# A change to a kernel

A Trainium2 kernel in Tile for eight cores. Each change is traced through the code before it is run; then its result is given, and at the end why.

## The kernel

This version passes the check below.

~~~python
import numpy as np
import ml_dtypes
from concourse import bass, mybir
AF = mybir.ActivationFunctionType
ALU = mybir.AluOpType
AX = mybir.AxisListType
ET = mybir.EngineType
BF = mybir.dt.bfloat16
FH = mybir.dt.float16
F32 = mybir.dt.float32
P = 128
NH = 8
DH = 16
NEG = -1e30
GRP = [list(range(8))]
def input_shard_spec():
    return {
        "x": (("core_a", "core_b"), None, None),
        "ctx_1024": (("core_a", "core_b"), None, None),
    }
def _const_f():
    i = np.arange(P)
    cols = [
        np.eye(P),
        (i[:, None] <= i[None, :]) * 1.0,
        (i[:, None] > i[None, :]) * -1.0,
        ((i[:, None] // DH) % 4 == np.arange(4)[None, :]) * 0.25,
        np.repeat(np.arange(8)[None, :], P, 0),
    ]
    return np.concatenate(cols, axis=1).astype(np.float32)
def _const_a():
    i = np.arange(P)
    cols = [
        np.where(i[:, None] <= i[None, :], 0.0, NEG),
        np.repeat((i[:, None] // DH == np.arange(NH)[None, :]) * 0.25, DH + 1, axis=1),
    ]
    return np.concatenate(cols, axis=1).astype(ml_dtypes.bfloat16)
def _const_b():
    o = np.zeros((40, NH, P))
    s = np.zeros((40, NH, P))
    for h in range(NH):
        o[h, h] = 1.0
        o[32 + h, h] = 1.0
        s[h, h] = -1.0
    e = np.zeros((40, 8))
    e[:8, :8] = -np.eye(8)
    fb = np.zeros((40, 2))
    fb[:, 0] = NEG
    return np.concatenate([o.reshape(40, -1), s.reshape(40, -1), e, fb], axis=1).astype(ml_dtypes.bfloat16)
def kernel(tc, ins, outs):
    nc = tc.nc
    out = outs[0]
    blob_f = nc.inline_tensor(_const_f(), name="blob_f")
    blob_a = nc.inline_tensor(_const_a(), name="blob_a")
    blob_b = nc.inline_tensor(_const_b(), name="blob_b")
    V, S, G, T = nc.vector, nc.scalar, nc.gpsimd, nc.tensor
    order = tc.manual_schedule(engines={ET.PE, ET.DVE, ET.Activation, ET.Pool, ET.SP})
    with tc.sbuf_pool(name="sb", bufs=1) as sb, tc.psum_pool(name="pa", bufs=1) as pa, order:
        def t(shape, dt, name):
            return sb.tile(shape, dt, name=name)
        X2 = t([P, 2, P], BF, "X2")
        C2 = t([P, 2, P], BF, "C2")
        CF = t([P, blob_f.shape[1]], F32, "CF")
        CA = t([P, blob_a.shape[1]], BF, "CA")
        CB = t([40, blob_b.shape[1]], BF, "CB")
        W = t([16, 3, P], BF, "W")
        gb = t([1, 16], BF, "gb")
        w1 = t([P, 8, 512], BF, "w1")
        w2 = t([P, 8, 4, P], BF, "w2")
        lns = t([1, P], BF, "lns")
        gg = t([1, 2], BF, "gg")
        sw = t([P, 8], BF, "sw")
        swb = t([1, 8], BF, "swb")
        b1 = t([P, 8, 512], BF, "b1")
        b2 = t([P, 8, P], BF, "b2")
        Ib = t([P, P], BF, "Ib")
        Ih = t([P, P], FH, "Ih")
        zb = t([P, 512], BF, "zb")
        on = t([P, P], BF, "on")
        onf = t([8, P], F32, "onf")
        If, Uf, Lf = CF[:, 0:128], CF[:, 128:256], CF[:, 256:384]
        HM = CF[:, 384:388]
        iota = CF[:, 388:396]
        MT = CA[:, 0:128]
        BD = CA[:, 128:264]
        Ones40 = CB[:, 0:1024]
        nSel = CB[:, 1024:2048]
        nI = CB[:, 2048:2056]
        FB = CB[0:8, 2056:2058]
        Ahl = t([40, P], BF, "Ahl")
        Mb = t([40, P], BF, "Mb")
        vO = t([P, 8, DH + 1], FH, "vO")
        vP = t([P, 8, DH + 1], BF, "vP")
        chalf = t([P, 2], F32, "chalf")
        ce = t([P, 8], F32, "ce")
        S.preload_act_table(AF.Softplus)
        nc.sync.dma_start(out=X2[:], in_=ins["x"][0].rearrange("(j p) d -> p j d", p=P))
        nc.scalar.dma_start(out=C2[:], in_=ins["ctx_1024"][0].rearrange("(j p) d -> p j d", p=P))
        G.dma_start(out=W[0:8], in_=ins["L0_xattn_igate_w"].rearrange("h (a d) -> h a d", a=3))
        G.dma_start(out=W[8:16], in_=ins["L0_xattn_fgate_w"].rearrange("h (a d) -> h a d", a=3))
        V.memset(zb[:], 0.0)
        V.memset(on[:], 1.0)
        V.memset(Ahl[:], 0.0)
        V.memset(Mb[:], 0.0)
        V.memset(chalf[:], -0.5)
        V.memset(ce[:], float(np.e))
        V.memset(onf[:], 1.0)
        V.memset(vO[:, :, DH:DH + 1], 1.0)
        V.memzero(b1[:])
        V.memzero(b2[:])
        rV = V.snap(V.partition_id() % 2)
        G.affine_select(out=Ib[:], in_=zb[:, 0:P], pattern=[[-1, P]], compare_op=ALU.not_equal, fill=1.0,
                        base=0, channel_multiplier=1)
        G.dma_start(out=gb[:, 0:8], in_=ins["L0_xattn_igate_b"][:].unsqueeze(0))
        G.dma_start(out=gb[:, 8:16], in_=ins["L0_xattn_fgate_b"][:].unsqueeze(0))
        rG = G.snap(G.partition_id() % 2)
        nc.sync.dma_start(out=CF[:], in_=blob_f[:, :])
        nc.sync.dma_start(out=CA[:], in_=blob_a[:, :])
        nc.sync.dma_start(out=CB[:], in_=blob_b[:, :])
        nc.sync.dma_start(out=w1[:], in_=ins["L0_ffn_w1"].rearrange("e d f -> d e f"))
        nc.sync.dma_start(out=w2[:], in_=ins["L0_ffn_w2"].rearrange("e (p c) d -> p e c d", c=4))
        def sel(tl, r):
            return tl[:, bass.ds(r, 1), :].rearrange("p a d -> p (a d)")
        trash = pa.tile([P, 512], F32, name="trash", tag="b7")
        def fill(n, w=512):
            for _ in range(n):
                T.matmul(trash[:, 0:w], zb[:, 0:P], zb[:, 0:w], start=True, stop=True)
        st = t([P, 2, 6], F32, "st")
        mv = t([P, 2, 2], F32, "mv")
        ve = t([P, 2], F32, "ve")
        rs = t([P, 2], F32, "rs")
        for j in range(2):
            V.bn_stats(st[:, j], X2[:, j])
        for j in range(2):
            V.bn_aggr(mv[:, j], st[:, j])
        V.tensor_scalar(ve[:], mv[:, :, 1], 1e-5, None, op0=ALU.add)
        G.tensor_tensor(rs[:], ve[:], chalf[:], op=ALU.pow)
        trx = pa.tile([P, 2, P], BF, name="trx", tag="b0")
        trc = pa.tile([P, 2, P], BF, name="trc", tag="b1")
        xT = t([P, 2, P], BF, "xT")
        cT = t([P, 2, P], BF, "cT")
        nm = t([16, 1], F32, "nm")
        junk = t([16, P], F32, "junk")
        Wc = t([16, P], BF, "Wc")
        wt = pa.tile([P, 2, 16], F32, name="wt", tag="b2")
        wT = t([P, 2, 16], BF, "wT")
        gq = pa.tile([P, 2, 16], F32, name="gq", tag="b3")
        gc = pa.tile([P, 2, 16], F32, name="gc", tag="b4")
        gcs = t([P, 2, 16], F32, "gcs")
        g = t([P, 2, 16], F32, "g")
        for j in range(2):
            T.transpose(trx[:, j], X2[:, j], Ib[:])
        for j in range(2):
            T.transpose(trc[:, j], C2[:, j], Ib[:])
        S.activation(junk[:], W[:, 0], AF.Identity, scale=-1.0 / P, accum_out=nm[:])
        S.activation(Wc[:], W[:, 0], AF.Identity, bias=nm[:])
        T.matmul(wt[:, 0], Wc[:], Ib[0:16, 0:16], start=True, stop=True)
        T.matmul(wt[:, 1], W[:, 1], Ib[0:16, 0:16], start=True, stop=False)
        T.matmul(wt[:, 1], W[:, 2], Ib[0:16, 0:16], start=False, stop=True)
        V.tensor_copy(out=xT[:], in_=trx[:])
        S.copy(cT[:], trc[:])
        S.copy(wT[:], wt[:])
        for j in range(2):
            T.matmul(gc[:, j], cT[:, j], wT[:, 1], start=True, stop=False)
            T.matmul(gc[:, j], on[0:1, :], gb[:], start=False, stop=True)
        for j in range(2):
            T.matmul(gq[:, j], xT[:, j], wT[:, 0], start=True, stop=True)
        V.tensor_copy(out=gcs[:], in_=gc[:])
        V.scalar_tensor_tensor(g[:, 0], gq[:, 0], rs[:, 0:1], gcs[:, 0], op0=ALU.mult, op1=ALU.add)
        V.scalar_tensor_tensor(g[:, 1], sel(gq, rV), rs[:, bass.ds(rV, 1)], sel(gcs, rV), op0=ALU.mult, op1=ALU.add)
        sp = t([P, 2, 8], F32, "sp")
        S.activation(sp[:], g[:, :, 8:16], AF.Softplus, scale=-1.0)
        S.preload_act_table_set("natural_log_exp_and_others")
        kM = t([P, 4, P], FH, "kM")
        for m in range(4):
            G.tensor_scalar(kM[:, m], sel(cT, rG), HM[:, m:m + 1], 0.0, op0=ALU.mult, op1=ALU.add)
        G.tensor_copy(out=vO[:, :, 0:DH], in_=sel(C2, rG).rearrange("p (h d) -> p h d", h=8))
        V.tensor_copy(out=Ih[:], in_=Ib[:])
        xn = t([P, P], FH, "xn")
        V.tensor_scalar(xn[:], sel(X2, rV), mv[:, bass.ds(rV, 1), 0], rs[:, bass.ds(rV, 1)],
                        op0=ALU.subtract, op1=ALU.mult)
        aP = pa.tile([8, P], F32, name="aP", tag="b2")
        aO = pa.tile([8, P], F32, name="aO", tag="b1")
        T.matmul(aP[:], g[:, 0, 0:8], If, start=True, stop=False)
        T.matmul(aP[:], sp[:, 0], Lf, start=False, stop=True)
        T.matmul(aO[:], g[:, 1, 0:8], If, start=True, stop=False)
        T.matmul(aO[:], sp[:, 1], Uf, start=False, stop=True)
        trq = pa.tile([P, P], FH, name="trq", tag="b0")
        T.transpose(trq[:], xn[:], Ih[:])
        qT = t([P, P], FH, "qT")
        V.tensor_copy(out=qT[:], in_=trq[:])
        AP_ = t([8, 1], F32, "AP_")
        AE = t([8, 1], F32, "AE")
        aOs = t([8, P], F32, "aOs")
        V.reduce_max(out=AP_[:], in_=aP[:], axis=AX.X)
        V.tensor_tensor(AE[:], AP_[:], FB[:, bass.ds(rV, 1)], op=ALU.add)
        V.tensor_copy(out=aOs[:], in_=aO[:])
        V.tensor_tensor_scan(Mb[0:8], aOs[:], aOs[:], AE[:], op0=ALU.max, op1=ALU.max)
        S.copy(Ahl[0:8], aOs[:])
        V.tensor_tensor(Ahl[32:40], aOs[:], Ahl[0:8], op=ALU.subtract)
        dA = t([8, 16], F32, "dA")
        V.tensor_scalar(dA[:, 0:8], If[0:8, 0:8], AP_[:], -1.0, op0=ALU.mult, op1=ALU.mult)
        V.tensor_scalar(dA[:, 8:16], If[0:8, 0:8], AE[:], None, op0=ALU.mult)
        qkp = []
        for hh in range(2):
            qkp.append(pa.tile([P, 4, P], F32, name=f"qk{hh}", tag=f"b{5 + hh}"))
        for m in range(4):
            for hh in range(2):
                ps = slice(64 * hh, 64 * hh + 64)
                T.matmul(qkp[hh][:, m], kM[ps, m], qT[ps, :], start=True, stop=True)
        lds = []
        for hh in range(2):
            ld = pa.tile([P, 4, P], F32, name=f"ld{hh}", tag=f"b{3 + hh}")
            lds.append(ld)
            T.matmul(ld[:], Ib[:], MT.unsqueeze(1).to_broadcast([P, 4, P]), start=True, stop=False)
        for hh in range(2):
            T.matmul(lds[hh][:].rearrange("p h d -> p (h d)"), Ahl[:], Ones40[:, hh * 512:(hh + 1) * 512],
                     start=False, stop=False)
        for hh in range(2):
            for h in range(4):
                T.matmul(lds[hh][:, h], nSel[:, (hh * 4 + h) * P:(hh * 4 + h + 1) * P], Mb[:], start=False, stop=(h == 3))
        zz = pa.tile([P, 16], F32, name="zz", tag="b0")
        T.matmul(zz[:, 0:8], Uf, sp[:, 1], start=True, stop=False)
        T.matmul(zz[:, 0:8], Mb[:], nI, start=False, stop=True)
        T.matmul(zz[:, 8:16], onf[:], dA[:, 8:16], start=True, stop=False)
        T.matmul(zz[:, 8:16], Mb[:], nI, start=False, stop=True)
        eP = pa.tile([P, 8], F32, name="eP", tag="b2")
        T.matmul(eP[:], Lf, sp[:, 0], start=True, stop=False)
        T.matmul(eP[:], If, g[:, 0, 0:8], start=False, stop=False)
        T.matmul(eP[:], onf[:], dA[:, 0:8], start=False, stop=True)
        ew = t([P, 8], F32, "ew")
        ez = t([P, 16], F32, "ez")
        Eb = t([P, 8, P], FH, "Eb")
        Cb = t([P, 8, P], FH, "Cb")
        qks = t([P, 8, P], FH, "qks")
        S.activation(Eb[:, 0:4], lds[0][:], AF.Exp)
        S.activation(ew[:], eP[:], AF.Exp)
        S.activation(Eb[:, 4:8], lds[1][:], AF.Exp)
        S.activation(ez[:], zz[:], AF.Exp)
        V.tensor_copy(out=qks[:, 0:4], in_=qkp[0][:])
        V.tensor_copy(out=qks[:, 4:8], in_=qkp[1][:])
        num = pa.tile([P, 8, DH + 1], F32, name="num", tag="b1")
        stp = pa.tile([P, 136], F32, name="stp", tag="b2")
        stb = t([P, 136], BF, "stb")
        pp = pa.tile([P, 8, DH + 1], F32, name="pp", tag="b0")
        V.tensor_tensor(Cb[:, 0:4], Eb[:, 0:4], qks[:, 0:4], op=ALU.mult)
        G.tensor_tensor(vP[:, :, 0:DH], C2[:, 0].rearrange("p (h d) -> p h d", h=8),
                        ew[:].unsqueeze(2).to_broadcast([P, 8, DH]), op=ALU.mult)
        G.tensor_copy(out=vP[:, :, DH:DH + 1], in_=ew[:].unsqueeze(2))
        V.tensor_tensor(Cb[:, 4:8], Eb[:, 4:8], qks[:, 4:8], op=ALU.mult)
        for h in range(4):
            T.matmul(num[:, h], Cb[:, h], vO[:, h], start=True, stop=True)
        T.matmul(stp[:], C2[:, 0], vP[:].rearrange("p h d -> p (h d)"), start=True, stop=True)
        V.tensor_tensor(stb[:], stp[:], BD, op=ALU.mult)
        for h in range(4, 8):
            T.matmul(num[:, h], Cb[:, h], vO[:, h], start=True, stop=True)
        T.matmul(pp[:].rearrange("p h d -> p (h d)"), qT[:], stb[:], start=True, stop=True)
        G.dma_start(out=gg[:, 0:1], in_=ins["g_xattn"][:].unsqueeze(0))
        G.dma_start(out=gg[:, 1:2], in_=ins["g_ffn"][:].unsqueeze(0))
        G.dma_start(out=lns[:], in_=ins["L0_xattn_ln_scale"][:].unsqueeze(0))
        G.dma_start(out=b1[0:1], in_=ins["L0_ffn_b1"][:].unsqueeze(0))
        G.dma_start(out=b2[0:1], in_=ins["L0_ffn_b2"][:].unsqueeze(0))
        G.dma_start(out=sw[:], in_=ins["L0_ffn_switch_w"][:, :])
        G.dma_start(out=swb[:], in_=ins["L0_ffn_switch_b"][:].unsqueeze(0))
        pw = t([P, 8, DH + 1], F32, "pw")
        em = t([P, 8], F32, "em")
        tot = t([P, 8, DH + 1], F32, "tot")
        dx = t([P, 8], F32, "dx")
        dn = t([P, 8], F32, "dn")
        rn = t([P, 8], F32, "rn")
        hb = t([P, 8, DH], F32, "hb")
        hf = hb[:].rearrange("p h d -> p (h d)")
        den = tot[:, :, DH]
        V.tensor_scalar(em[:], ez[:, 0:8], 1e-6, None, op0=ALU.add)
        V.tensor_tensor(pw[:], pp[:], ez[:, 8:16].unsqueeze(2).to_broadcast([P, 8, DH + 1]), op=ALU.mult)
        V.tensor_tensor(tot[:], num[:], pw[:], op=ALU.add)
        V.scalar_tensor_tensor(dx[:], den, 1e-6, em[:], op0=ALU.add, op1=ALU.max)
        V.scalar_tensor_tensor(dn[:], den, 1e-6, dx[:], op0=ALU.subtract, op1=ALU.max, reverse0=True)
        V.reciprocal(rn[:], dn[:])
        V.tensor_tensor(hb[:], tot[:, :, 0:DH], rn[:].unsqueeze(2).to_broadcast([P, 8, DH]), op=ALU.mult)
        def stats(src, n):
            s6 = t([P, 6], F32, f"s6{n}")
            m2 = t([P, 2], F32, f"m2{n}")
            lv = t([P, 1], F32, f"lv{n}")
            rr = t([P, 1], F32, f"rr{n}")
            V.bn_stats(s6[:], src)
            V.bn_aggr(m2[:], s6[:])
            S.activation(lv[:], m2[:, 1:2], AF.Ln, bias=eps[:])
            S.activation(rr[:], lv[:], AF.Exp, scale=-0.5)
            return m2, rr
        eps = t([P, 1], F32, "eps")
        G.memset(eps[:], 1e-5)
        e2 = t([1, 2], F32, "e2")
        th = t([1, 2], F32, "th")
        grow = t([1, P + 1], F32, "grow")
        gsp = pa.tile([P, P + 1], F32, name="gsp", tag="b2")
        gs = t([P, P + 1], F32, "gs")
        S.activation(e2[:], gg[:], AF.Exp, scale=2.0)
        G.tensor_scalar(e2[:], e2[:], 1.0, 0.0, op0=ALU.add, op1=ALU.add)
        V.reciprocal(e2[:], e2[:])
        G.tensor_scalar(th[:], e2[:], -2.0, 1.0, op0=ALU.mult, op1=ALU.add)
        G.tensor_scalar(grow[:, 0:P], lns[:], th[:, 0:1], 0.0, op0=ALU.mult, op1=ALU.add)
        G.tensor_copy(out=grow[:, P:P + 1], in_=th[:, 1:2])
        T.matmul(gsp[:], onf[0:1, :], grow[:], start=True, stop=True)
        S.copy(gs[:], gsp[:])
        m2, rr = stats(hf, "h")
        hg = t([P, P], F32, "hg")
        x2 = t([P, P], F32, "x2")
        V.scalar_tensor_tensor(hg[:], hf, m2[:, 0:1], gs[:, 0:P], op0=ALU.subtract, op1=ALU.mult)
        V.scalar_tensor_tensor(x2[:], hg[:], rr[:], sel(X2, rV), op0=ALU.mult, op1=ALU.add)
        m3, r3 = stats(x2[:], "x")
        S.preload_act_table(AF.Gelu_apprx_tanh)
        tf = t([P, P], FH, "tf")
        V.tensor_scalar(tf[:], x2[:], m3[:, 0:1], r3[:], op0=ALU.subtract, op1=ALU.mult)
        fill(8)
        hps = {}
        def h_bank(e):
            hps[e] = pa.tile([P, 4, P], F32, name=f"hp{e}", tag=f"b{3 + e % 4}")
            for c in range(4):
                T.matmul(hps[e][:, c], b1[:, e, c::4], on[:], start=True, stop=False)
        trt = pa.tile([P, P], FH, name="trt", tag="b0")
        T.transpose(trt[:], tf[:], Ih[:])
        tT = t([P, P], FH, "tT")
        V.tensor_copy(out=tT[:], in_=trt[:])
        lg = pa.tile([P, 8], F32, name="lg", tag="b1")
        mx8 = t([P, 8], F32, "mx8")
        ix8 = t([P, 8], mybir.dt.uint32, "ix8")
        ixf = t([P, 1], F32, "ixf")
        oh = t([P, 8], F32, "oh")
        dl = t([P, 8], F32, "dl")
        el = t([P, 8], F32, "el")
        se = t([P, 1], F32, "se")
        cf = t([P, 8], F32, "cf")
        lgs = t([P, 8], F32, "lgs")
        ys = [pa.tile([P, 4, P], F32, name=f"y{k}", tag=("b2", "b7")[k]) for k in range(2)]
        ob = t([P, P], BF, "ob")
        ges = {}
        def w1_bank(e):
            for c in range(4):
                T.matmul(hps[e][:, c], b1[:, e, c::4], on[:], start=True, stop=False)
                T.matmul(hps[e][:, c], w1[:, e, c::4], tT[:], start=False, stop=True)
            ge = sb.tile([P, 4, P], BF, name=f"ge{e}", tag="ge", bufs=4)
            ges[e] = ge
            S.activation(ge[:], hps[e][:], AF.Gelu_apprx_tanh)
        def w2_bank(e):
            y = ys[e // 4]
            T.matmul(y[:, e % 4], on[:], b2[:, e], start=True, stop=False)
            for c in range(4):
                T.matmul(y[:, e % 4], ges[e][:, c], w2[:, e, c], start=False, stop=(c == 3))
        state = {"acc": x2}
        def pick(e):
            y = ys[e // 4]
            nacc = ob if e == 7 else t([P, P], F32, f"acc{e}")
            V.scalar_tensor_tensor(nacc[:], y[:, e % 4], cf[:, e:e + 1], state["acc"][:], op0=ALU.mult, op1=ALU.add)
            state["acc"] = nacc
        for e in range(8):
            hps[e] = pa.tile([P, 4, P], F32, name=f"hp{e}", tag=f"b{3 + e % 4}")
            w1_bank(e)
            if e == 0:
                T.matmul(lg[:], tT[:], sw[:], start=True, stop=False)
                T.matmul(lg[:], on[0:1, :], swb[:], start=False, stop=True)
                V.tensor_copy(out=lgs[:], in_=lg[:])
                V.max(out=mx8[:], in_=lgs[:])
                V.max_index(out=ix8[:], in_max=mx8[:], in_values=lgs[:])
                V.tensor_scalar(dl[:], lgs[:], mx8[:, 0:1], None, op0=ALU.subtract)
                G.tensor_tensor(el[:], ce[:], dl[:], op=ALU.pow)
                V.tensor_copy(out=ixf[:], in_=ix8[:, 0:1])
                V.tensor_scalar(oh[:], iota, ixf[:], gs[:, P:P + 1], op0=ALU.is_equal, op1=ALU.mult)
                V.reduce_sum(out=se[:], in_=el[:], axis=AX.X)
                V.reciprocal(se[:], se[:])
                V.tensor_scalar(cf[:], oh[:], se[:], None, op0=ALU.mult)
            if e >= 1:
                w2_bank(e - 1)
                pick(e - 1)
        w2_bank(7)
        pick(7)
        every = t([P, 8, P], BF, "every")
        with tc.collective(replica_groups=GRP, shared_outs=[every[:]], sems=1) as cc:
            (recv,) = cc.sems
            cc.remote_dma_broadcast_einops(every[:], ob[:], remote_sem=recv, repeat="R p f -> S p R f")
            cc.wait_inc(recv, 16, acquire=[every[:]])
        nc.sync.dma_start(out=out[:, :, :].rearrange("b (h p) d -> p (b h) d", p=P), in_=every[:])
~~~

## The check

Each version is built for the chip and then run in the instruction-level simulator with its race detector on. The run must end, and the outputs must be finite and agree with the reference within bounds. A version can fail by a data race, a semaphore race, a deadlock, NaN or inf, wrong values, a read of memory that it has not written, or a refusal by the build. The simulator fills memory that was never written with NaN and refuses most reads of bytes that still belong to an earlier tile. Tile gives a tile its slot at its first write; tiles of one tag take their slots in the order in which the code first writes them, while other ready work may be reordered; a deadlock over slots is found when the kernel is built.

## Change 1, to the kernel above

~~~diff
--- before.py
+++ after.py
@@ -12,129 +12,130 @@
 NH = 8
 DH = 16
 NEG = -1e30
+OFF = -float(2.0 ** 99)
+QS = 16.0
 GRP = [list(range(8))]
 def input_shard_spec():
     return {
         "x": (("core_a", "core_b"), None, None),
         "ctx_1024": (("core_a", "core_b"), None, None),
     }
-def _const_f():
-    i = np.arange(P)
-    cols = [
-        np.eye(P),
-        (i[:, None] <= i[None, :]) * 1.0,
-        (i[:, None] > i[None, :]) * -1.0,
-        ((i[:, None] // DH) % 4 == np.arange(4)[None, :]) * 0.25,
-        np.repeat(np.arange(8)[None, :], P, 0),
-    ]
-    return np.concatenate(cols, axis=1).astype(np.float32)
 def _const_a():
     i = np.arange(P)
     cols = [
         np.where(i[:, None] <= i[None, :], 0.0, NEG),
-        np.repeat((i[:, None] // DH == np.arange(NH)[None, :]) * 0.25, DH + 1, axis=1),
+        np.repeat((i[:, None] // DH == np.arange(NH)[None, :]) * (0.25 / QS), DH + 1, axis=1),
+        ((i[:, None] // DH) % 4 == np.arange(4)[None, :]) * (0.25 / QS),
+        np.repeat(np.arange(8)[None, :], P, 0),
     ]
     return np.concatenate(cols, axis=1).astype(ml_dtypes.bfloat16)
-def _const_b():
-    o = np.zeros((40, NH, P))
-    s = np.zeros((40, NH, P))
-    for h in range(NH):
-        o[h, h] = 1.0
-        o[32 + h, h] = 1.0
-        s[h, h] = -1.0
-    e = np.zeros((40, 8))
-    e[:8, :8] = -np.eye(8)
-    fb = np.zeros((40, 2))
-    fb[:, 0] = NEG
-    return np.concatenate([o.reshape(40, -1), s.reshape(40, -1), e, fb], axis=1).astype(ml_dtypes.bfloat16)
 def kernel(tc, ins, outs):
     nc = tc.nc
     out = outs[0]
-    blob_f = nc.inline_tensor(_const_f(), name="blob_f")
     blob_a = nc.inline_tensor(_const_a(), name="blob_a")
-    blob_b = nc.inline_tensor(_const_b(), name="blob_b")
     V, S, G, T = nc.vector, nc.scalar, nc.gpsimd, nc.tensor
     order = tc.manual_schedule(engines={ET.PE, ET.DVE, ET.Activation, ET.Pool, ET.SP})
     with tc.sbuf_pool(name="sb", bufs=1) as sb, tc.psum_pool(name="pa", bufs=1) as pa, order:
         def t(shape, dt, name):
             return sb.tile(shape, dt, name=name)
+        def sel(tl, r):
+            return tl[:, bass.ds(r, 1), :].rearrange("p a d -> p (a d)")
         X2 = t([P, 2, P], BF, "X2")
         C2 = t([P, 2, P], BF, "C2")
-        CF = t([P, blob_f.shape[1]], F32, "CF")
         CA = t([P, blob_a.shape[1]], BF, "CA")
-        CB = t([40, blob_b.shape[1]], BF, "CB")
         W = t([16, 3, P], BF, "W")
-        gb = t([1, 16], BF, "gb")
         w1 = t([P, 8, 512], BF, "w1")
         w2 = t([P, 8, 4, P], BF, "w2")
-        lns = t([1, P], BF, "lns")
-        gg = t([1, 2], BF, "gg")
+        LNS = t([P, P], BF, "LNS")
+        GG = t([P, 2], BF, "GG")
         sw = t([P, 8], BF, "sw")
-        swb = t([1, 8], BF, "swb")
-        b1 = t([P, 8, 512], BF, "b1")
+        gbp = t([P, 16], BF, "gbp")
+        swp = t([P, 8], BF, "swp")
+        b1 = t([P, 512], BF, "b1")
         b2 = t([P, 8, P], BF, "b2")
         Ib = t([P, P], BF, "Ib")
         Ih = t([P, P], FH, "Ih")
+        Iq = t([P, P], FH, "Iq")
+        If = t([P, P], F32, "If")
+        Uf = t([P, P], F32, "Uf")
+        Lf = t([P, P], F32, "Lf")
         zb = t([P, 512], BF, "zb")
+        zf = t([P, P], F32, "zf")
+        onf = t([P, P], F32, "onf")
+        nof = t([P, P], F32, "nof")
         on = t([P, P], BF, "on")
-        onf = t([8, P], F32, "onf")
-        If, Uf, Lf = CF[:, 0:128], CF[:, 128:256], CF[:, 256:384]
-        HM = CF[:, 384:388]
-        iota = CF[:, 388:396]
+        FBt = t([P, 2], F32, "FBt")
+        gP = t([P, 8], F32, "gP")
+        pI = t([40, 8], BF, "pI")
+        nI = t([40, 8], BF, "nI")
+        pH = t([40, P], BF, "pH")
+        nH = t([40, P], BF, "nH")
         MT = CA[:, 0:128]
         BD = CA[:, 128:264]
-        Ones40 = CB[:, 0:1024]
-        nSel = CB[:, 1024:2048]
-        nI = CB[:, 2048:2056]
-        FB = CB[0:8, 2056:2058]
+        HM = CA[:, 264:268]
+        iota = CA[:, 268:276]
         Ahl = t([40, P], BF, "Ahl")
         Mb = t([40, P], BF, "Mb")
+        AEb = t([40, 1], BF, "AEb")
+        dA = t([40, 8], BF, "dA")
         vO = t([P, 8, DH + 1], FH, "vO")
+        vP1 = t([P, 8, DH + 1], BF, "vP1")
         vP = t([P, 8, DH + 1], BF, "vP")
         chalf = t([P, 2], F32, "chalf")
         ce = t([P, 8], F32, "ce")
         S.preload_act_table(AF.Softplus)
         nc.sync.dma_start(out=X2[:], in_=ins["x"][0].rearrange("(j p) d -> p j d", p=P))
-        nc.scalar.dma_start(out=C2[:], in_=ins["ctx_1024"][0].rearrange("(j p) d -> p j d", p=P))
-        G.dma_start(out=W[0:8], in_=ins["L0_xattn_igate_w"].rearrange("h (a d) -> h a d", a=3))
-        G.dma_start(out=W[8:16], in_=ins["L0_xattn_fgate_w"].rearrange("h (a d) -> h a d", a=3))
+        G.dma_start(out=C2[:], in_=ins["ctx_1024"][0].rearrange("(j p) d -> p j d", p=P))
+        nc.sync.dma_start(out=W[0:8], in_=ins["L0_xattn_igate_w"].rearrange("h (a d) -> h a d", a=3))
+        nc.sync.dma_start(out=W[8:16], in_=ins["L0_xattn_fgate_w"].rearrange("h (a d) -> h a d", a=3))
         V.memset(zb[:], 0.0)
+        V.memset(gbp[:], 0.0)
+        V.memset(zf[:], 0.0)
+        V.memset(onf[:], 1.0)
+        V.memset(nof[:], -1.0)
         V.memset(on[:], 1.0)
-        V.memset(Ahl[:], 0.0)
-        V.memset(Mb[:], 0.0)
         V.memset(chalf[:], -0.5)
         V.memset(ce[:], float(np.e))
-        V.memset(onf[:], 1.0)
-        V.memset(vO[:, :, DH:DH + 1], 1.0)
-        V.memzero(b1[:])
-        V.memzero(b2[:])
+        V.memset(FBt[:, 0:1], OFF)
+        V.memset(FBt[:, 1:2], 0.0)
         rV = V.snap(V.partition_id() % 2)
         G.affine_select(out=Ib[:], in_=zb[:, 0:P], pattern=[[-1, P]], compare_op=ALU.not_equal, fill=1.0,
                         base=0, channel_multiplier=1)
-        G.dma_start(out=gb[:, 0:8], in_=ins["L0_xattn_igate_b"][:].unsqueeze(0))
-        G.dma_start(out=gb[:, 8:16], in_=ins["L0_xattn_fgate_b"][:].unsqueeze(0))
+        nc.sync.dma_start(out=gbp[0:1, 0:8], in_=ins["L0_xattn_igate_b"][:].unsqueeze(0))
+        nc.sync.dma_start(out=gbp[0:1, 8:16], in_=ins["L0_xattn_fgate_b"][:].unsqueeze(0))
+        nc.sync.dma_start(out=CA[:], in_=blob_a[:, :])
+        G.affine_select(out=If[:], in_=zf[:], pattern=[[-1, P]], compare_op=ALU.not_equal, fill=1.0,
+                        base=0, channel_multiplier=1)
+        G.affine_select(out=Lf[:], in_=nof[:], pattern=[[-1, P]], compare_op=ALU.is_gt, fill=0.0,
+                        base=0, channel_multiplier=1)
+        G.affine_select(out=Uf[:], in_=onf[:], pattern=[[1, P]], compare_op=ALU.is_ge, fill=0.0,
+                        base=0, channel_multiplier=-1)
         rG = G.snap(G.partition_id() % 2)
-        nc.sync.dma_start(out=CF[:], in_=blob_f[:, :])
-        nc.sync.dma_start(out=CA[:], in_=blob_a[:, :])
-        nc.sync.dma_start(out=CB[:], in_=blob_b[:, :])
+        nc.sync.dma_start(out=GG[:, 0:1], in_=ins["g_xattn"][:].unsqueeze(0).to_broadcast([P, 1]))
+        nc.sync.dma_start(out=GG[:, 1:2], in_=ins["g_ffn"][:].unsqueeze(0).to_broadcast([P, 1]))
+        nc.sync.dma_start(out=LNS[:], in_=ins["L0_xattn_ln_scale"][:].unsqueeze(0).to_broadcast([P, P]))
+        V.memset(swp[:], 0.0)
+        V.memset(Mb[:], 0.0)
+        V.memset(Ahl[:], 0.0)
+        V.memset(pI[:], 0.0)
+        V.memset(AEb[:], 0.0)
+        V.memset(dA[:], 0.0)
+        V.memset(vO[:, :, DH:DH + 1], 1.0)
+        V.memset(vP1[:, :, DH:DH + 1], 1.0)
+        V.memset(b1[:], 0.0)
         nc.sync.dma_start(out=w1[:], in_=ins["L0_ffn_w1"].rearrange("e d f -> d e f"))
+        nc.sync.dma_start(out=b1[0:8], in_=ins["L0_ffn_b1"][:, :])
+        nc.sync.dma_start(out=sw[:], in_=ins["L0_ffn_switch_w"][:, :])
+        nc.sync.dma_start(out=swp[0:1], in_=ins["L0_ffn_switch_b"][:].unsqueeze(0))
         nc.sync.dma_start(out=w2[:], in_=ins["L0_ffn_w2"].rearrange("e (p c) d -> p e c d", c=4))
-        def sel(tl, r):
-            return tl[:, bass.ds(r, 1), :].rearrange("p a d -> p (a d)")
         trash = pa.tile([P, 512], F32, name="trash", tag="b7")
         def fill(n, w=512):
             for _ in range(n):
                 T.matmul(trash[:, 0:w], zb[:, 0:P], zb[:, 0:w], start=True, stop=True)
+        fill(4)
         st = t([P, 2, 6], F32, "st")
         mv = t([P, 2, 2], F32, "mv")
-        ve = t([P, 2], F32, "ve")
         rs = t([P, 2], F32, "rs")
-        for j in range(2):
-            V.bn_stats(st[:, j], X2[:, j])
-        for j in range(2):
-            V.bn_aggr(mv[:, j], st[:, j])
-        V.tensor_scalar(ve[:], mv[:, :, 1], 1e-5, None, op0=ALU.add)
-        G.tensor_tensor(rs[:], ve[:], chalf[:], op=ALU.pow)
         trx = pa.tile([P, 2, P], BF, name="trx", tag="b0")
         trc = pa.tile([P, 2, P], BF, name="trc", tag="b1")
         xT = t([P, 2, P], BF, "xT")
@@ -148,21 +149,30 @@
         gc = pa.tile([P, 2, 16], F32, name="gc", tag="b4")
         gcs = t([P, 2, 16], F32, "gcs")
         g = t([P, 2, 16], F32, "g")
+        ve = t([P, 2], F32, "ve")
         for j in range(2):
             T.transpose(trx[:, j], X2[:, j], Ib[:])
         for j in range(2):
-            T.transpose(trc[:, j], C2[:, j], Ib[:])
+            V.bn_stats(st[:, j], X2[:, j])
+        for j in range(2):
+            V.bn_aggr(mv[:, j], st[:, j])
+        V.tensor_scalar(ve[:], mv[:, :, 1], 1e-5, None, op0=ALU.add)
+        G.tensor_tensor(rs[:], ve[:], chalf[:], op=ALU.pow)
+        V.tensor_copy(out=xT[:], in_=trx[:])
         S.activation(junk[:], W[:, 0], AF.Identity, scale=-1.0 / P, accum_out=nm[:])
         S.activation(Wc[:], W[:, 0], AF.Identity, bias=nm[:])
-        T.matmul(wt[:, 0], Wc[:], Ib[0:16, 0:16], start=True, stop=True)
+        for j in range(2):
+            T.transpose(trc[:, j], C2[:, j], Ib[:])
+        V.tensor_copy(out=cT[:], in_=trc[:])
+        V.tensor_copy(out=pI[0:8], in_=Ib[0:8, 0:8])
         T.matmul(wt[:, 1], W[:, 1], Ib[0:16, 0:16], start=True, stop=False)
         T.matmul(wt[:, 1], W[:, 2], Ib[0:16, 0:16], start=False, stop=True)
-        V.tensor_copy(out=xT[:], in_=trx[:])
-        S.copy(cT[:], trc[:])
+        T.matmul(wt[:, 0], Wc[:], Ib[0:16, 0:16], start=True, stop=True)
         S.copy(wT[:], wt[:])
+        fill(1)
         for j in range(2):
             T.matmul(gc[:, j], cT[:, j], wT[:, 1], start=True, stop=False)
-            T.matmul(gc[:, j], on[0:1, :], gb[:], start=False, stop=True)
+            T.matmul(gc[:, j], on[:], gbp[:], start=False, stop=True)
         for j in range(2):
             T.matmul(gq[:, j], xT[:, j], wT[:, 0], start=True, stop=True)
         V.tensor_copy(out=gcs[:], in_=gc[:])
@@ -171,113 +181,111 @@
         sp = t([P, 2, 8], F32, "sp")
         S.activation(sp[:], g[:, :, 8:16], AF.Softplus, scale=-1.0)
         S.preload_act_table_set("natural_log_exp_and_others")
-        kM = t([P, 4, P], FH, "kM")
-        for m in range(4):
-            G.tensor_scalar(kM[:, m], sel(cT, rG), HM[:, m:m + 1], 0.0, op0=ALU.mult, op1=ALU.add)
-        G.tensor_copy(out=vO[:, :, 0:DH], in_=sel(C2, rG).rearrange("p (h d) -> p h d", h=8))
-        V.tensor_copy(out=Ih[:], in_=Ib[:])
+        V.tensor_scalar(gP[:], g[:, 0, 0:8], FBt[:, bass.ds(rV, 1)], None, op0=ALU.add)
+        V.tensor_scalar(Iq[:], Ib[:], QS, None, op0=ALU.mult)
         xn = t([P, P], FH, "xn")
         V.tensor_scalar(xn[:], sel(X2, rV), mv[:, bass.ds(rV, 1), 0], rs[:, bass.ds(rV, 1)],
                         op0=ALU.subtract, op1=ALU.mult)
+        kM = t([P, 4, P], FH, "kM")
+        G.tensor_tensor(kM[:], sel(cT, rG).unsqueeze(1).to_broadcast([P, 4, P]),
+                        HM.unsqueeze(2).to_broadcast([P, 4, P]), op=ALU.mult)
+        G.tensor_copy(out=vO[:, :, 0:DH], in_=sel(C2, rG).rearrange("p (h d) -> p h d", h=8))
+        G.tensor_copy(out=vP1[:, :, 0:DH], in_=C2[:, 0].rearrange("p (h d) -> p h d", h=8))
         aP = pa.tile([8, P], F32, name="aP", tag="b2")
         aO = pa.tile([8, P], F32, name="aO", tag="b1")
-        T.matmul(aP[:], g[:, 0, 0:8], If, start=True, stop=False)
-        T.matmul(aP[:], sp[:, 0], Lf, start=False, stop=True)
-        T.matmul(aO[:], g[:, 1, 0:8], If, start=True, stop=False)
-        T.matmul(aO[:], sp[:, 1], Uf, start=False, stop=True)
-        trq = pa.tile([P, P], FH, name="trq", tag="b0")
-        T.transpose(trq[:], xn[:], Ih[:])
+        fill(1)
+        T.matmul(aP[:], gP[:], If[:], start=True, stop=False)
+        T.matmul(aO[:], g[:, 1, 0:8], If[:], start=True, stop=False)
+        T.matmul(aP[:], sp[:, 0], Lf[:], start=False, stop=True)
+        T.matmul(aO[:], sp[:, 1], Uf[:], start=False, stop=True)
+        trq = pa.tile([P, P], F32, name="trq", tag="b0")
+        T.matmul(trq[:], xn[:], Iq[:], start=True, stop=True)
         qT = t([P, P], FH, "qT")
+        AP_ = t([8, 1], F32, "AP_")
+        V.tensor_copy(out=pI[32:40], in_=Ib[32:40, 32:40])
+        V.tensor_scalar(nI[:], Ib[0:40, 0:8], -1.0, None, op0=ALU.mult)
+        V.tensor_copy(out=pH[:].rearrange("p (h d) -> p h d", h=8), in_=pI[:].unsqueeze(2).to_broadcast([40, 8, DH]))
+        V.tensor_scalar(nH[:], pH[:], -1.0, None, op0=ALU.mult)
+        V.reduce_max(out=AP_[:], in_=aP[:], axis=AX.X)
+        V.tensor_tensor_scan(Mb[0:8], zf[0:8], aO[:], AP_[:], op0=ALU.add, op1=ALU.max)
         V.tensor_copy(out=qT[:], in_=trq[:])
-        AP_ = t([8, 1], F32, "AP_")
-        AE = t([8, 1], F32, "AE")
-        aOs = t([8, P], F32, "aOs")
-        V.reduce_max(out=AP_[:], in_=aP[:], axis=AX.X)
-        V.tensor_tensor(AE[:], AP_[:], FB[:, bass.ds(rV, 1)], op=ALU.add)
-        V.tensor_copy(out=aOs[:], in_=aO[:])
-        V.tensor_tensor_scan(Mb[0:8], aOs[:], aOs[:], AE[:], op0=ALU.max, op1=ALU.max)
-        S.copy(Ahl[0:8], aOs[:])
-        V.tensor_tensor(Ahl[32:40], aOs[:], Ahl[0:8], op=ALU.subtract)
-        dA = t([8, 16], F32, "dA")
-        V.tensor_scalar(dA[:, 0:8], If[0:8, 0:8], AP_[:], -1.0, op0=ALU.mult, op1=ALU.mult)
-        V.tensor_scalar(dA[:, 8:16], If[0:8, 0:8], AE[:], None, op0=ALU.mult)
-        qkp = []
+        S.copy(Ahl[0:8], aO[:])
+        V.tensor_scalar(dA[0:8], nI[0:8], AP_[:], None, op0=ALU.mult)
+        V.tensor_copy(out=AEb[0:8], in_=AP_[:])
+        V.tensor_tensor(Ahl[32:40], aO[:], Ahl[0:8], op=ALU.subtract)
+        lds = [pa.tile([P, 4, P], F32, name=f"ld{hh}", tag=f"b{3 + hh}") for hh in range(2)]
+        qkp = [pa.tile([P, 4, P], F32, name=f"qk{hh}", tag=f"b{5 + hh}") for hh in range(2)]
+        eP = pa.tile([P, 8], F32, name="eP", tag="b0")
+        wz = pa.tile([P, P + 8], F32, name="wz", tag="b2")
         for hh in range(2):
-            qkp.append(pa.tile([P, 4, P], F32, name=f"qk{hh}", tag=f"b{5 + hh}"))
+            T.matmul(lds[hh][:], Ib[:], MT.unsqueeze(1).to_broadcast([P, 4, P]), start=True, stop=False)
         for m in range(4):
             for hh in range(2):
                 ps = slice(64 * hh, 64 * hh + 64)
                 T.matmul(qkp[hh][:, m], kM[ps, m], qT[ps, :], start=True, stop=True)
-        lds = []
+        T.matmul(eP[:], Lf[:], sp[:, 0], start=True, stop=False)
+        T.matmul(eP[:], If[:], gP[:], start=False, stop=False)
+        T.matmul(eP[:], on[0:40, :], dA[:], start=False, stop=True)
+        T.matmul(wz[:, 0:P], nH[:], Mb[:], start=True, stop=False)
+        T.matmul(wz[:, 0:P], pH[:], AEb[:].to_broadcast([40, P]), start=False, stop=True)
+        T.matmul(wz[:, P:P + 8], Mb[:], nI[:], start=True, stop=False)
+        T.matmul(wz[:, P:P + 8], Uf[:], sp[:, 1], start=False, stop=True)
+        ld4 = [lds[hh][:].rearrange("p h d -> p (h d)") for hh in range(2)]
         for hh in range(2):
-            ld = pa.tile([P, 4, P], F32, name=f"ld{hh}", tag=f"b{3 + hh}")
-            lds.append(ld)
-            T.matmul(ld[:], Ib[:], MT.unsqueeze(1).to_broadcast([P, 4, P]), start=True, stop=False)
-        for hh in range(2):
-            T.matmul(lds[hh][:].rearrange("p h d -> p (h d)"), Ahl[:], Ones40[:, hh * 512:(hh + 1) * 512],
+            T.matmul(ld4[hh], Ahl[:], pI[:, hh * 4:hh * 4 + 4].unsqueeze(2).to_broadcast([40, 4, P]),
                      start=False, stop=False)
-        for hh in range(2):
             for h in range(4):
-                T.matmul(lds[hh][:, h], nSel[:, (hh * 4 + h) * P:(hh * 4 + h + 1) * P], Mb[:], start=False, stop=(h == 3))
-        zz = pa.tile([P, 16], F32, name="zz", tag="b0")
-        T.matmul(zz[:, 0:8], Uf, sp[:, 1], start=True, stop=False)
-        T.matmul(zz[:, 0:8], Mb[:], nI, start=False, stop=True)
-        T.matmul(zz[:, 8:16], onf[:], dA[:, 8:16], start=True, stop=False)
-        T.matmul(zz[:, 8:16], Mb[:], nI, start=False, stop=True)
-        eP = pa.tile([P, 8], F32, name="eP", tag="b2")
-        T.matmul(eP[:], Lf, sp[:, 0], start=True, stop=False)
-        T.matmul(eP[:], If, g[:, 0, 0:8], start=False, stop=False)
-        T.matmul(eP[:], onf[:], dA[:, 0:8], start=False, stop=True)
+                k = hh * 4 + h
+                T.matmul(lds[hh][:, h], nI[:, k:k + 1].to_broadcast([40, P]), Mb[:], start=False, stop=(h == 3))
         ew = t([P, 8], F32, "ew")
-        ez = t([P, 16], F32, "ez")
+        ez = t([P, P + 8], F32, "ez")
         Eb = t([P, 8, P], FH, "Eb")
         Cb = t([P, 8, P], FH, "Cb")
         qks = t([P, 8, P], FH, "qks")
-        S.activation(Eb[:, 0:4], lds[0][:], AF.Exp)
+        S.copy(qks[:, 0:4], qkp[0][:])
         S.activation(ew[:], eP[:], AF.Exp)
-        S.activation(Eb[:, 4:8], lds[1][:], AF.Exp)
-        S.activation(ez[:], zz[:], AF.Exp)
-        V.tensor_copy(out=qks[:, 0:4], in_=qkp[0][:])
+        S.activation(ez[:], wz[:], AF.Exp)
+        for q in range(4):
+            S.activation(Eb[:, 2 * q:2 * q + 2], lds[q // 2][:, (q % 2) * 2:(q % 2) * 2 + 2], AF.Exp)
+        e2 = t([P, 2], F32, "e2")
+        S.activation(e2[:], GG[:], AF.Exp, scale=2.0)
         V.tensor_copy(out=qks[:, 4:8], in_=qkp[1][:])
         num = pa.tile([P, 8, DH + 1], F32, name="num", tag="b1")
-        stp = pa.tile([P, 136], F32, name="stp", tag="b2")
-        stb = t([P, 136], BF, "stb")
-        pp = pa.tile([P, 8, DH + 1], F32, name="pp", tag="b0")
-        V.tensor_tensor(Cb[:, 0:4], Eb[:, 0:4], qks[:, 0:4], op=ALU.mult)
-        G.tensor_tensor(vP[:, :, 0:DH], C2[:, 0].rearrange("p (h d) -> p h d", h=8),
-                        ew[:].unsqueeze(2).to_broadcast([P, 8, DH]), op=ALU.mult)
-        G.tensor_copy(out=vP[:, :, DH:DH + 1], in_=ew[:].unsqueeze(2))
-        V.tensor_tensor(Cb[:, 4:8], Eb[:, 4:8], qks[:, 4:8], op=ALU.mult)
-        for h in range(4):
-            T.matmul(num[:, h], Cb[:, h], vO[:, h], start=True, stop=True)
+        stp = pa.tile([P, 136], F32, name="stp", tag="b0")
+        stb = t([P, 136], FH, "stb")
+        qTw = t([P, P], FH, "qTw")
+        em = t([P, 8], F32, "em")
+        G.tensor_tensor(vP[:], vP1[:], ew[:].unsqueeze(2).to_broadcast([P, 8, DH + 1]), op=ALU.mult)
+        G.tensor_scalar(em[:], ez[:, P:P + 8], 1e-6, 0.0, op0=ALU.add, op1=ALU.add)
         T.matmul(stp[:], C2[:, 0], vP[:].rearrange("p h d -> p (h d)"), start=True, stop=True)
         V.tensor_tensor(stb[:], stp[:], BD, op=ALU.mult)
-        for h in range(4, 8):
-            T.matmul(num[:, h], Cb[:, h], vO[:, h], start=True, stop=True)
-        T.matmul(pp[:].rearrange("p h d -> p (h d)"), qT[:], stb[:], start=True, stop=True)
-        G.dma_start(out=gg[:, 0:1], in_=ins["g_xattn"][:].unsqueeze(0))
-        G.dma_start(out=gg[:, 1:2], in_=ins["g_ffn"][:].unsqueeze(0))
-        G.dma_start(out=lns[:], in_=ins["L0_xattn_ln_scale"][:].unsqueeze(0))
-        G.dma_start(out=b1[0:1], in_=ins["L0_ffn_b1"][:].unsqueeze(0))
-        G.dma_start(out=b2[0:1], in_=ins["L0_ffn_b2"][:].unsqueeze(0))
-        G.dma_start(out=sw[:], in_=ins["L0_ffn_switch_w"][:, :])
-        G.dma_start(out=swb[:], in_=ins["L0_ffn_switch_b"][:].unsqueeze(0))
-        pw = t([P, 8, DH + 1], F32, "pw")
-        em = t([P, 8], F32, "em")
-        tot = t([P, 8, DH + 1], F32, "tot")
+        V.tensor_tensor(qTw[:], qT[:], ez[:, 0:P], op=ALU.mult)
+        T.matmul(num[:].rearrange("p h d -> p (h d)"), qTw[:], stb[:], start=True, stop=False)
+        for q in range(4):
+            hs = slice(2 * q, 2 * q + 2)
+            V.tensor_tensor(Cb[:, hs], Eb[:, hs], qks[:, hs], op=ALU.mult)
+            for h in range(2 * q, 2 * q + 2):
+                T.matmul(num[:, h], Cb[:, h], vO[:, h], start=False, stop=(h == 7))
+        th = t([P, 2], F32, "th")
+        e3 = t([P, 2], F32, "e3")
+        e4 = t([P, 2], F32, "e4")
+        gs = t([P, P], F32, "gs")
+        G.tensor_scalar(e3[:], e2[:], 1.0, 0.0, op0=ALU.add, op1=ALU.add)
         dx = t([P, 8], F32, "dx")
         dn = t([P, 8], F32, "dn")
         rn = t([P, 8], F32, "rn")
         hb = t([P, 8, DH], F32, "hb")
         hf = hb[:].rearrange("p h d -> p (h d)")
-        den = tot[:, :, DH]
-        V.tensor_scalar(em[:], ez[:, 0:8], 1e-6, None, op0=ALU.add)
-        V.tensor_tensor(pw[:], pp[:], ez[:, 8:16].unsqueeze(2).to_broadcast([P, 8, DH + 1]), op=ALU.mult)
-        V.tensor_tensor(tot[:], num[:], pw[:], op=ALU.add)
+        den = num[:, :, DH]
+        V.reciprocal(e4[:], e3[:])
+        G.tensor_scalar(th[:], e4[:], -2.0, 1.0, op0=ALU.mult, op1=ALU.add)
+        G.tensor_scalar(gs[:], LNS[:], th[:, 0:1], 0.0, op0=ALU.mult, op1=ALU.add)
+        G.memset(b2[:], 0.0)
+        nc.sync.dma_start(out=b2[0:1], in_=ins["L0_ffn_b2"][:].unsqueeze(0))
         V.scalar_tensor_tensor(dx[:], den, 1e-6, em[:], op0=ALU.add, op1=ALU.max)
         V.scalar_tensor_tensor(dn[:], den, 1e-6, dx[:], op0=ALU.subtract, op1=ALU.max, reverse0=True)
         V.reciprocal(rn[:], dn[:])
-        V.tensor_tensor(hb[:], tot[:, :, 0:DH], rn[:].unsqueeze(2).to_broadcast([P, 8, DH]), op=ALU.mult)
+        V.tensor_tensor(hb[:], num[:, :, 0:DH], rn[:].unsqueeze(2).to_broadcast([P, 8, DH]), op=ALU.mult)
         def stats(src, n):
             s6 = t([P, 6], F32, f"s6{n}")
             m2 = t([P, 2], F32, f"m2{n}")
@@ -290,39 +298,34 @@
             return m2, rr
         eps = t([P, 1], F32, "eps")
         G.memset(eps[:], 1e-5)
-        e2 = t([1, 2], F32, "e2")
-        th = t([1, 2], F32, "th")
-        grow = t([1, P + 1], F32, "grow")
-        gsp = pa.tile([P, P + 1], F32, name="gsp", tag="b2")
-        gs = t([P, P + 1], F32, "gs")
-        S.activation(e2[:], gg[:], AF.Exp, scale=2.0)
-        G.tensor_scalar(e2[:], e2[:], 1.0, 0.0, op0=ALU.add, op1=ALU.add)
-        V.reciprocal(e2[:], e2[:])
-        G.tensor_scalar(th[:], e2[:], -2.0, 1.0, op0=ALU.mult, op1=ALU.add)
-        G.tensor_scalar(grow[:, 0:P], lns[:], th[:, 0:1], 0.0, op0=ALU.mult, op1=ALU.add)
-        G.tensor_copy(out=grow[:, P:P + 1], in_=th[:, 1:2])
-        T.matmul(gsp[:], onf[0:1, :], grow[:], start=True, stop=True)
-        S.copy(gs[:], gsp[:])
         m2, rr = stats(hf, "h")
         hg = t([P, P], F32, "hg")
         x2 = t([P, P], F32, "x2")
-        V.scalar_tensor_tensor(hg[:], hf, m2[:, 0:1], gs[:, 0:P], op0=ALU.subtract, op1=ALU.mult)
+        V.scalar_tensor_tensor(hg[:], hf, m2[:, 0:1], gs[:], op0=ALU.subtract, op1=ALU.mult)
+        V.tensor_copy(out=Ih[:], in_=Ib[:])
         V.scalar_tensor_tensor(x2[:], hg[:], rr[:], sel(X2, rV), op0=ALU.mult, op1=ALU.add)
         m3, r3 = stats(x2[:], "x")
         S.preload_act_table(AF.Gelu_apprx_tanh)
         tf = t([P, P], FH, "tf")
         V.tensor_scalar(tf[:], x2[:], m3[:, 0:1], r3[:], op0=ALU.subtract, op1=ALU.mult)
-        fill(8)
+        trash2 = pa.tile([P, 512], F32, name="trash2", tag="b2")
+        def fill2(n, w=512):
+            for _ in range(n):
+                T.matmul(trash2[:, 0:w], zb[:, 0:P], zb[:, 0:w], start=True, stop=True)
         hps = {}
-        def h_bank(e):
-            hps[e] = pa.tile([P, 4, P], F32, name=f"hp{e}", tag=f"b{3 + e % 4}")
+        def bias1(e):
+            hps[e] = pa.tile([P, 4, P], F32, name=f"hp{e}", tag=f"b{(3, 4, 5, 6, 7, 0)[e % 6]}")
             for c in range(4):
-                T.matmul(hps[e][:, c], b1[:, e, c::4], on[:], start=True, stop=False)
-        trt = pa.tile([P, P], FH, name="trt", tag="b0")
+                T.matmul(hps[e][:, c], b1[:, c::4], Ib[:, e:e + 1].to_broadcast([P, P]), start=(c == 0),
+                         stop=False)
+        for e in range(6):
+            bias1(e)
+        fill2(8)
+        trt = pa.tile([P, P], FH, name="trt", tag="b2")
         T.transpose(trt[:], tf[:], Ih[:])
         tT = t([P, P], FH, "tT")
         V.tensor_copy(out=tT[:], in_=trt[:])
-        lg = pa.tile([P, 8], F32, name="lg", tag="b1")
+        lg = pa.tile([P, 8], F32, name="lg", tag="b2")
         mx8 = t([P, 8], F32, "mx8")
         ix8 = t([P, 8], mybir.dt.uint32, "ix8")
         ixf = t([P, 1], F32, "ixf")
@@ -330,50 +333,72 @@
         dl = t([P, 8], F32, "dl")
         el = t([P, 8], F32, "el")
         se = t([P, 1], F32, "se")
+        s1 = t([P, 1], F32, "s1")
+        s2 = t([P, 1], F32, "s2")
         cf = t([P, 8], F32, "cf")
         lgs = t([P, 8], F32, "lgs")
-        ys = [pa.tile([P, 4, P], F32, name=f"y{k}", tag=("b2", "b7")[k]) for k in range(2)]
         ob = t([P, P], BF, "ob")
         ges = {}
         def w1_bank(e):
             for c in range(4):
-                T.matmul(hps[e][:, c], b1[:, e, c::4], on[:], start=True, stop=False)
-                T.matmul(hps[e][:, c], w1[:, e, c::4], tT[:], start=False, stop=True)
+                T.matmul(hps[e][:, c], w1[:, e, c::4], tT[:], start=False, stop=(c == 3))
             ge = sb.tile([P, 4, P], BF, name=f"ge{e}", tag="ge", bufs=4)
             ges[e] = ge
             S.activation(ge[:], hps[e][:], AF.Gelu_apprx_tanh)
         def w2_bank(e):
-            y = ys[e // 4]
-            T.matmul(y[:, e % 4], on[:], b2[:, e], start=True, stop=False)
+            y = ys[e % 2]
+            T.matmul(y[:, e // 2], on[:], b2[:, e], start=True, stop=False)
             for c in range(4):
-                T.matmul(y[:, e % 4], ges[e][:, c], w2[:, e, c], start=False, stop=(c == 3))
-        state = {"acc": x2}
+                T.matmul(y[:, e // 2], ges[e][:, c], w2[:, e, c], start=False, stop=(c == 3))
+        state = {}
         def pick(e):
-            y = ys[e // 4]
-            nacc = ob if e == 7 else t([P, P], F32, f"acc{e}")
-            V.scalar_tensor_tensor(nacc[:], y[:, e % 4], cf[:, e:e + 1], state["acc"][:], op0=ALU.mult, op1=ALU.add)
-            state["acc"] = nacc
-        for e in range(8):
-            hps[e] = pa.tile([P, 4, P], F32, name=f"hp{e}", tag=f"b{3 + e % 4}")
+            yv = ys[e % 2][:, e // 2]
+            if e == 0:
+                a = t([P, P], F32, "acc0")
+                V.tensor_scalar(a[:], yv, oh[:, 0:1], None, op0=ALU.mult)
+            elif e < 4:
+                a = t([P, P], F32, f"acc{e}")
+                V.scalar_tensor_tensor(a[:], yv, oh[:, e:e + 1], state["acc"][:], op0=ALU.mult, op1=ALU.add)
+            else:
+                a = ob if e == 7 else t([P, P], F32, f"acc{e}")
+                V.scalar_tensor_tensor(a[:], yv, cf[:, e:e + 1], state["acc"][:], op0=ALU.mult, op1=ALU.add)
+            state["acc"] = a
+        ys = []
+        w1_bank(0)
+        T.matmul(lg[:], tT[:], sw[:], start=True, stop=False)
+        T.matmul(lg[:], on[:], swp[:], start=False, stop=True)
+        V.tensor_copy(out=lgs[:], in_=lg[:])
+        V.max(out=mx8[:], in_=lgs[:])
+        V.tensor_scalar(dl[:], lgs[:], mx8[:, 0:1], None, op0=ALU.subtract)
+        V.max_index(out=ix8[:], in_max=mx8[:], in_values=lgs[:])
+        G.tensor_tensor(el[:], ce[:], dl[:], op=ALU.pow)
+        V.tensor_copy(out=ixf[:], in_=ix8[:, 0:1])
+        V.tensor_scalar(oh[:], iota, ixf[:], None, op0=ALU.is_equal)
+        for e in (1, 2, 3):
             w1_bank(e)
-            if e == 0:
-                T.matmul(lg[:], tT[:], sw[:], start=True, stop=False)
-                T.matmul(lg[:], on[0:1, :], swb[:], start=False, stop=True)
-                V.tensor_copy(out=lgs[:], in_=lg[:])
-                V.max(out=mx8[:], in_=lgs[:])
-                V.max_index(out=ix8[:], in_max=mx8[:], in_values=lgs[:])
-                V.tensor_scalar(dl[:], lgs[:], mx8[:, 0:1], None, op0=ALU.subtract)
-                G.tensor_tensor(el[:], ce[:], dl[:], op=ALU.pow)
-                V.tensor_copy(out=ixf[:], in_=ix8[:, 0:1])
-                V.tensor_scalar(oh[:], iota, ixf[:], gs[:, P:P + 1], op0=ALU.is_equal, op1=ALU.mult)
+        ys = [pa.tile([P, 4, P], F32, name=f"y{k}", tag=("b1", "b2")[k]) for k in range(2)]
+        w2_bank(0)
+        pick(0)
+        w1_bank(4)
+        w2_bank(1)
+        pick(1)
+        for e in (5, 6, 7):
+            if e > 5:
+                bias1(e)
+            w1_bank(e)
+            w2_bank(e - 3)
+            pick(e - 3)
+            if e == 6:
                 V.reduce_sum(out=se[:], in_=el[:], axis=AX.X)
-                V.reciprocal(se[:], se[:])
-                V.tensor_scalar(cf[:], oh[:], se[:], None, op0=ALU.mult)
-            if e >= 1:
-                w2_bank(e - 1)
-                pick(e - 1)
-        w2_bank(7)
-        pick(7)
+                V.reciprocal(s1[:], se[:])
+                V.tensor_tensor(s2[:], s1[:], th[:, 1:2], op=ALU.mult)
+                V.tensor_scalar(cf[:], oh[:], s2[:], None, op0=ALU.mult)
+                a = t([P, P], F32, "accx")
+                V.scalar_tensor_tensor(a[:], state["acc"][:], s2[:], x2[:], op0=ALU.mult, op1=ALU.add)
+                state["acc"] = a
+        for e in (5, 6, 7):
+            w2_bank(e)
+            pick(e)
         every = t([P, 8, P], BF, "every")
         with tc.collective(replica_groups=GRP, shared_outs=[every[:]], sems=1) as cc:
             (recv,) = cc.sems
~~~

### Trace

1. The diff, hunk by hunk.
- Constants: `OFF`=-2^99 and `QS`=16; blobs f and b go; `blob_a` gains HM and iota, 128+136+4+8=276 columns.
- Tiles: `If/Uf/Lf/Iq/pI/nI/pH/nH/AEb/gP/FBt/vP1/gbp/swp/GG/LNS` appear; `b1` shrinks to [P,512].
- DMAs: most parameter loads move from the gpsimd queue to sync; C2 moves to gpsimd.
- Gate front end: reordered, with `fill` in b7.
- Prefix and decay: `aP` from `gP`, `trq` as a matmul into an fp32 tile, `wz` in b2, `eP` then `stp` in b0, `num` in b1 now also holding the prefix term.
- Gates: tanh computed on all partitions.
- FFN: `bias1` over tags 3,4,5,6,7,0; `y0/y1` in b1/b2; new pick order.

2. Constants built on chip. `If`: value p-j, keep 0 where nonzero, else 1: the identity. `Lf`: p-j > 0 keeps -1, else 0, matching `(i>j)*-1`. `Uf`: j-p >= 0 keeps 1, matching `i<=j`. The sources `zf`, `nof`, `onf` are memset first. `pI` is zeroed, then rows 0:8 and 32:40 receive identity blocks; `nI` is -I in rows 0:8 and zero in 8:40. Every row of the K=40 operands is written: `Mb`, `Ahl`, `AEb`, `dA` are all memset over 40 rows.

3. Zero-padded biases. `T.matmul(gc[:, j], on[:], gbp[:]...)` sums 128 rows; `gbp` is zeroed before row 0 is loaded, so the sum is the bias. `swp` has the same shape. `b2` gets `G.memset(b2[:], 0.0)` and then the sync DMA of row 0, a tracked write-after-write. These match the old K=1 products.

4. Does moving DMAs to sync introduce a cast, which the Trainium skill's DMA page reserves for GpSimd? X2, w1 and w2 already travelled on sync into BF tiles, so those inputs are bf16. The dtype of gate weights, `g_*` and biases is not printed. A uniform bf16 set is the natural reading; a small refusal risk stays.

5. Is -2^99 harmless on r=0? `gP = g + OFF` rounds to exactly -2^99. `aP` is then -2^99 everywhere, as sp terms are absorbed; `AP_`=-2^99. `dA` diagonal is (-1)(-2^99)=2^99, exact in bf16. `eP`: the small Lf term, then -2^99, then +2^99, giving 0; `ew`=1. `wz[:,0:P]` = -Mb + AEb, about -2^99, and exp gives 0. The scan starts at -2^99, and `max(0+state, aO)` gives aO[0] at t=0, so Mb is finite. `qTw` is 0 and the prefix vanishes with no inf.

6. On r=1 `dA` is bf16(-AP_) and `AEb` is bf16(AP_). The same rounding enters `ew` as exp(..-AP) and `ez` as exp(AP-Mb), so it cancels. `wz[:, P:P+8]` is -Mb plus Uf·sp, the old `zz[:,0:8]`.

7. Layout and scale. `pH[h, 16h..16h+15]`=1, so `wz` row f holds AE-Mb of head f//16 per token, the orientation of `qT` [feature, token]. `qT` carries 16; HM and BD carry 0.25/16; each product is 0.25. fp16 holds 16·xn (around 80 at five sigma) and stb (a few units) comfortably.

8. `lds`: `Ahl` against `pI[:, 4hh:4hh+4]` broadcast adds hi row h and lo row 32+h, as Ones40 did. Then `nI[:, k:k+1].to_broadcast([40, P])` selects -Mb[k]. The output is `ld4` [P,512] while the moving operand is [40,4,P]: 512 elements each. Whether the builder compares ranks is not on the page; counts agree.

9. Accumulation flags. `num`: one start=True over 136 columns, then eight head matmuls add. `bias1`: c=0 with start clears the 2 KiB bank; c=1..3 find clear bits and overwrite, and `w1_bank` adds. The Trainium skill's PSUM page names this idiom as sound for disjoint columns. `wz`'s second start clears only bits after the first group is finished; `wt` and `y` likewise close each group before the next start in that bank.

10. Can S and V now collide on `aO` in b1? The scan and `S.copy(Ahl[0:8], aO[:])` both read it. They are accesses of one PSUM tile from two engines, which Tile serializes by bank. `qkp[0]` goes to S and `qkp[1]` to V in different banks. No vector operation takes two PSUM tensors: `den` pairs with `em` or `dx`, `num` with `rn`. GpSimd operands (`ez`, `ew`, `cT`, `HM`) are all SBUF.

11. Slots, in write order. b0: trx, trq, eP, stp, hp5. b1: trc, aO, num, y0. b2: wt, aP, wz, trash2, trt, lg, y1. b3: gq, ld0, hp0, hp6. b4: gc, ld1, hp1, hp7. b5: qk0, hp2. b6: qk1, hp3. b7: trash, hp4. Each predecessor's last reader precedes the next first write: `eP` follows the qT copy, `stp` follows ew, hp5 follows stb, `wz` follows reduce_max, `num` follows the Ahl subtraction, y1 follows the lgs copy. No PE wait points at later PE work.

12. `ge` ring of 4: w1(0), w1(1..3), w2(0), w1(4), w2(1), w1(5), w2(2), bias1(6), w1(6), w2(3), bias1(7), w1(7), w2(4). ge4 needs w2(0), ge5 w2(1), ge6 w2(2), ge7 w2(3): all earlier. hp6 waits on gelu 0. No cycle.

13. Pick algebra: e=0..3 sum oh·y; at e=6, after pick(3), `accx` = sum·s2 + x2 and `cf` = oh·s2 is written; pick(4) at e=7 is its first reader. s2 = th1/se, the old weight. `el` on Pool precedes `reduce_sum`, and `iota` 0..7 is exact in bf16.

14. Cross-engine order: V's `reciprocal(e4)` needs G's `e3`, which needs S's `e2`; G's vP and em, ahead of e3, need only `ew` and `ez`. `stb` needs `vP`. No loop closes.

15. Weighing: no certain fault was found. The riskiest new access is the start=False write of unstarted columns in `bias1`, closed by `start=(c == 0)` clearing the whole bank. Remaining doubt lies in step 8's ranks and step 4's dtypes. The forecast is a pass.

Verdict before the run: it passes the check (chance of passing: 77 in 100).

### Result

The version passed the check.

## Why change 1 passed

A near version produced NaN or inf:

~~~text
concourse.bass_interp.WorkerFailure: Worker process crashed during simulation: 1 (exit code 1), 2 (exit code 1), 3 (exit code 1), 4 (exit code 1), 5 (exit code 1), 6 (exit code 1), 7 (exit code 1), 8 (exit code 1)
Worker 1 raised bass_rust.NonfiniteError: dt.float32@wz_275_set:[[136, 128], [1, 136]]_acted has 1024 nonfinite elements, 5.88235294117647%
(The other workers' errors are in this exception's `raised`, and on stderr.)
~~~

From that version to this one (the hunks that bear on the fault; 6 others are left out):

~~~diff
--- before.py
+++ after.py
@@ -65,5 +65,6 @@
         nof = t([P, P], F32, "nof")
         on = t([P, P], BF, "on")
-        FBt = t([P, 2, 2, 16], F32, "FBt")
+        FBt = t([P, 2], F32, "FBt")
+        gP = t([P, 8], F32, "gP")
         pI = t([40, 8], BF, "pI")
         nI = t([40, 8], BF, "nI")
@@ -96,6 +97,6 @@
         V.memset(chalf[:], -0.5)
         V.memset(ce[:], float(np.e))
-        V.memset(FBt[:], 0.0)
-        V.memset(FBt[:, 0, 0, 0:8], OFF)
+        V.memset(FBt[:, 0:1], OFF)
+        V.memset(FBt[:, 1:2], 0.0)
         rV = V.snap(V.partition_id() % 2)
         G.affine_select(out=Ib[:], in_=zb[:, 0:P], pattern=[[-1, P]], compare_op=ALU.not_equal, fill=1.0,
@@ -175,5 +176,5 @@
         for j in range(2):
             T.matmul(gq[:, j], xT[:, j], wT[:, 0], start=True, stop=True)
-        V.tensor_tensor(gcs[:], gc[:], FBt[:, bass.ds(rV, 1), :, :].rearrange("p a j o -> p (a j) o"), op=ALU.add)
+        V.tensor_copy(out=gcs[:], in_=gc[:])
         V.scalar_tensor_tensor(g[:, 0], gq[:, 0], rs[:, 0:1], gcs[:, 0], op0=ALU.mult, op1=ALU.add)
         V.scalar_tensor_tensor(g[:, 1], sel(gq, rV), rs[:, bass.ds(rV, 1)], sel(gcs, rV), op0=ALU.mult, op1=ALU.add)
@@ -181,4 +182,5 @@
         S.activation(sp[:], g[:, :, 8:16], AF.Softplus, scale=-1.0)
         S.preload_act_table_set("natural_log_exp_and_others")
+        V.tensor_scalar(gP[:], g[:, 0, 0:8], FBt[:, bass.ds(rV, 1)], None, op0=ALU.add)
         V.tensor_scalar(Iq[:], Ib[:], QS, None, op0=ALU.mult)
         xn = t([P, P], FH, "xn")
@@ -193,5 +195,5 @@
         aO = pa.tile([8, P], F32, name="aO", tag="b1")
         fill(1)
-        T.matmul(aP[:], g[:, 0, 0:8], If[:], start=True, stop=False)
+        T.matmul(aP[:], gP[:], If[:], start=True, stop=False)
         T.matmul(aO[:], g[:, 1, 0:8], If[:], start=True, stop=False)
         T.matmul(aP[:], sp[:, 0], Lf[:], start=False, stop=True)
@@ -223,5 +225,5 @@
                 T.matmul(qkp[hh][:, m], kM[ps, m], qT[ps, :], start=True, stop=True)
         T.matmul(eP[:], Lf[:], sp[:, 0], start=True, stop=False)
-        T.matmul(eP[:], If[:], g[:, 0, 0:8], start=False, stop=False)
+        T.matmul(eP[:], If[:], gP[:], start=False, stop=False)
         T.matmul(eP[:], on[0:40, :], dA[:], start=False, stop=True)
         T.matmul(wz[:, 0:P], nH[:], Mb[:], start=True, stop=False)
~~~

It passes because the switch-off value reaches only the prefix path and the start of the scan, where the max drops it. On a core with `rV` = 0, `gP` is `g[:, 0, 0:8]` plus -2^99, and only `aP` and `eP` read it. `aO` reads `g[:, 1, 0:8]`, whose addend `sel(gcs, rV)` comes from a plain copy of `gc`. So the scan, started at about -2^99, takes finite `aO` values; `Mb` stays ordinary and `exp(-Mb + Uf·sp)` is finite.

The near version put the offset into `gcs[:, 0, 0:8]` itself. With `rV` = 0, `sel(gcs, rV)` takes that same half, so the own-block input gates, `aO` and `Mb` all became about -2^99. Then `wz[:, P:P+8]` held about +2^99, which Exp turns into inf. The message fits: 1024 = 128 × 8 elements of 128 × 136 = 17408, 5.88 %, in the tile `wz` as `_acted`. The first 128 columns are -Mb + AE, near 0 there, and stay finite. The other workers' texts are not printed; Worker 1 being an `rV` = 0 core is likely.

The rule is the code's: the same half of `gcs` serves prefix and own block when `rV` = 0. The kernel before the change was protected because it added `FB` only to `AP_`, giving `AE`.

On a chip. No chip run of this version is shown, and a pass in the simulator leaves that open.

The trace in hindsight. The forecast was right. Step 5 decided it: "so Mb is finite". It assumes a clean `aO` without quoting the line that keeps `g[:, 1]` free of the offset, so the risk was only partly closed; step 15 ranked `bias1` higher instead.

Step 3, "match the old K=1 products": false for `b2`, which already stood as a zeroed 128-row operand against `on[:]`; only `gb` and `swb` were K=1.

Step 14, "need only `ew` and `ez`": `vP` also reads `vP1`, filled earlier by Pool and a Vector memset, so no cycle follows.

Step 4 guessed the input dtypes and step 8 left operand ranks open; the pass settles both for the build.

To carry over. When a mask offset is folded into a shared gate tile, follow every reader of that tile for each value of the runtime index, and check that the large value cancels before any Exp or arrives there negative, as in `wz[:, 0:P]`, where Exp gives 0.
